# FFN part: the apply step of the spec0 normalisation moved from the end of spec1a into the chunks of spec1b

A Trainium2 kernel in raw Bass, reviewed for correctness before it was run.

## The reference

~~~python
import numpy as np
import jax
import jax.numpy as jnp
def _softmax(x, axis=-1):
    return jax.nn.softmax(x, axis=axis)
def _gelu(x):
    return jax.nn.gelu(x, approximate=True)
def _silu(x):
    return jax.nn.silu(x)
def _sigmoid(x):
    return jax.nn.sigmoid(x)
def _layernorm(x, axis=-1, eps=1e-05):
    m = jnp.mean(x, axis=axis, keepdims=True)
    v = jnp.var(x, axis=axis, keepdims=True)
    return (x - m) / jnp.sqrt(v + eps)
def _scatter_add(tgt, idx, src, axis=0):
    return tgt.at[idx].add(src)
def _segment_sum(src, seg, n):
    return jax.ops.segment_sum(src, seg, n)
kernel_name = 'mk_perceiver_d1_seqx_r2_522e7c'
def setup_inputs(seed: int=0):
    np.random.seed(seed)
    _w = jnp.asarray
    def _rec_inputs():
        import jax
        import jax.numpy as jnp
        _rk = jax.random.key(seed)
        x = -0.0002928 + 1 * jax.random.normal(jax.random.fold_in(_rk, 1), (1, 256, 512), jnp.float32)
        _lenS = 256 - jax.random.randint(jax.random.fold_in(_rk, 7), (1,), 0, max(1, 256 // 4) + 1, jnp.int32)
        _lenS2 = 25088 - jax.random.randint(jax.random.fold_in(_rk, 8), (1,), 0, max(1, 25088 // 4) + 1, jnp.int32)
        _ctx_1024P = jax.random.normal(jax.random.fold_in(_rk, 11), (1, 16, 512), jnp.float32)
        _ctx_1024c = jax.random.dirichlet(jax.random.fold_in(_rk, 511), 0.3 * jnp.ones((16,), jnp.float32), (1, 25088))
        _ctx_1024t = jnp.einsum('bsk,bkd->bsd', _ctx_1024c, _ctx_1024P)
        _ctx_1024t = _ctx_1024t * jax.lax.rsqrt(jnp.mean(jnp.square(_ctx_1024t)) + 1e-12) * 0.953939
        ctx_1024 = -1.39393e-06 + 0.999914 * (_ctx_1024t + 0.3 * jax.random.normal(jax.random.fold_in(_rk, 611), (1, 25088, 512), jnp.float32))
        return (x, ctx_1024)
    x, ctx_1024 = _rec_inputs()
    def _L0_xattn_setup():
        import jax, jax.numpy as jnp
        import numpy as np
        NUM_HEADS = 16
        EPS = 1e-05
        def _layernorm(x, gamma, beta):
            mu = jnp.mean(x, axis=-1, keepdims=True)
            var = jnp.var(x, axis=-1, keepdims=True)
            return (x - mu) * jax.lax.rsqrt(var + EPS) * gamma + beta
        key = jax.random.key(seed)
        ks = jax.random.split(key, 10)
        B, L, C = (1, 2048, 512)
        D = C // NUM_HEADS
        s = 0.02
        return {'q': jax.random.normal(ks[0], (B, L, C), dtype=jnp.float32), 'k': jax.random.normal(ks[1], (B, L, C), dtype=jnp.float32), 'v': jax.random.normal(ks[2], (B, L, C), dtype=jnp.float32), 'Wq': jax.random.normal(ks[3], (C, C), dtype=jnp.float32) * s, 'Wk': jax.random.normal(ks[4], (C, C), dtype=jnp.float32) * s, 'Wv': jax.random.normal(ks[5], (C, C), dtype=jnp.float32) * s, 'gq': jnp.ones((D,), jnp.float32), 'bq': jnp.zeros((D,), jnp.float32), 'gk': jnp.ones((D,), jnp.float32), 'bk': jnp.zeros((D,), jnp.float32), 'Wp': jax.random.normal(ks[6], (C, C), dtype=jnp.float32) * s, 'bp': jnp.zeros((C,), jnp.float32)}
    _L0_xattn_all = _L0_xattn_setup()
    _L0_xattn_in = {k: v for k, v in _L0_xattn_all.items() if k in ('Wq', 'Wk', 'Wv', 'gq', 'bq', 'gk', 'bk', 'Wp', 'bp')}
    del _L0_xattn_all
    def _L0_attn_setup():
        import jax, jax.numpy as jnp
        import numpy as np
        B, L, E, H = (1, 2048, 512, 16)
        D = E // H
        EPS = 1e-06
        key = jax.random.key(seed)
        k1, k2, k3 = jax.random.split(key, 3)
        x = jax.random.normal(k1, (B, L, E), dtype=jnp.float32)
        qkv_w = jax.random.normal(k2, (E, 3 * E), dtype=jnp.float32) / np.sqrt(E)
        qkv_b = jnp.zeros((3 * E,), dtype=jnp.float32)
        out_w = jax.random.normal(k3, (E, E), dtype=jnp.float32) / np.sqrt(E)
        out_b = jnp.zeros((E,), dtype=jnp.float32)
        return {'x': x, 'qkv_w': qkv_w, 'qkv_b': qkv_b, 'out_w': out_w, 'out_b': out_b}
    _L0_attn_all = _L0_attn_setup()
    _L0_attn_in = {k: v for k, v in _L0_attn_all.items() if k in ('qkv_w', 'qkv_b', 'out_w', 'out_b')}
    del _L0_attn_all
    def _L0_ffn_setup():
        import jax, jax.numpy as jnp
        import numpy as np
        B, S, H, F, E, K = (2, 1024, 512, 2048, 8, 2)
        def _ln(x, g, b, eps=1e-05):
            m = jnp.mean(x, axis=-1, keepdims=True)
            v = jnp.var(x, axis=-1, keepdims=True)
            return (x - m) / jnp.sqrt(v + eps) * g + b
        def _gelu(x):
            return jax.nn.gelu(x, approximate=False)
        key = jax.random.key(seed)
        ks = jax.random.split(key, 12)
        F2 = F // 2
        return {'hidden_states': jax.random.normal(ks[0], (B, S, H), jnp.float32), 'ln_g': jnp.ones((H,), jnp.float32), 'ln_b': jnp.zeros((H,), jnp.float32), 'router_w': jax.random.normal(ks[1], (H, E), jnp.float32) * 0.01, 'up_W': jax.random.normal(ks[2], (E, H, F), jnp.float32) * 0.02, 'up_b': jnp.zeros((E, F), jnp.float32), 'down_W': jax.random.normal(ks[3], (E, F, H), jnp.float32) * 0.02, 'down_b': jnp.zeros((E, H), jnp.float32), 'spec0_W': jax.random.normal(ks[4], (2, F, F), jnp.float32) * 0.02, 'spec0_b': jnp.zeros((2, F), jnp.float32), 'ln0_g': jnp.ones((2, F), jnp.float32), 'ln0_b': jnp.zeros((2, F), jnp.float32), 'spec1a_W': jax.random.normal(ks[5], (2, F, F2), jnp.float32) * 0.02, 'spec1a_b': jnp.zeros((2, F2), jnp.float32), 'spec1b_W': jax.random.normal(ks[6], (2, F2, F), jnp.float32) * 0.02, 'spec1b_b': jnp.zeros((2, F), jnp.float32), 'ln1_g': jnp.ones((2, F), jnp.float32), 'ln1_b': jnp.zeros((2, F), jnp.float32), 'spec2_W': jax.random.normal(ks[7], (2, F, F), jnp.float32) * 0.02, 'spec2_b': jnp.zeros((2, F), jnp.float32)}
    _L0_ffn_all = _L0_ffn_setup()
    _L0_ffn_in = {k: v for k, v in _L0_ffn_all.items() if k in ('ln_g', 'ln_b', 'router_w', 'up_W', 'up_b', 'down_W', 'down_b', 'spec0_W', 'spec0_b', 'ln0_g', 'ln0_b', 'spec1a_W', 'spec1a_b', 'spec1b_W', 'spec1b_b', 'ln1_g', 'ln1_b', 'spec2_W', 'spec2_b')}
    del _L0_ffn_all
    return {'x': x, 'ctx_1024': ctx_1024, 'L0_xattn_Wq': _L0_xattn_in['Wq'], 'L0_xattn_Wk': _L0_xattn_in['Wk'], 'L0_xattn_Wv': _L0_xattn_in['Wv'], 'L0_xattn_gq': _L0_xattn_in['gq'], 'L0_xattn_bq': _L0_xattn_in['bq'], 'L0_xattn_gk': _L0_xattn_in['gk'], 'L0_xattn_bk': _L0_xattn_in['bk'], 'L0_xattn_Wp': _L0_xattn_in['Wp'], 'L0_xattn_bp': _L0_xattn_in['bp'], 'L0_attn_qkv_w': _L0_attn_in['qkv_w'], 'L0_attn_qkv_b': _L0_attn_in['qkv_b'], 'L0_attn_out_w': _L0_attn_in['out_w'], 'L0_attn_out_b': _L0_attn_in['out_b'], 'L0_ffn_ln_g': _L0_ffn_in['ln_g'], 'L0_ffn_ln_b': _L0_ffn_in['ln_b'], 'L0_ffn_router_w': _L0_ffn_in['router_w'], 'L0_ffn_up_W': _L0_ffn_in['up_W'], 'L0_ffn_up_b': _L0_ffn_in['up_b'], 'L0_ffn_down_W': _L0_ffn_in['down_W'], 'L0_ffn_down_b': _L0_ffn_in['down_b'], 'L0_ffn_spec0_W': _L0_ffn_in['spec0_W'], 'L0_ffn_spec0_b': _L0_ffn_in['spec0_b'], 'L0_ffn_ln0_g': _L0_ffn_in['ln0_g'], 'L0_ffn_ln0_b': _L0_ffn_in['ln0_b'], 'L0_ffn_spec1a_W': _L0_ffn_in['spec1a_W'], 'L0_ffn_spec1a_b': _L0_ffn_in['spec1a_b'], 'L0_ffn_spec1b_W': _L0_ffn_in['spec1b_W'], 'L0_ffn_spec1b_b': _L0_ffn_in['spec1b_b'], 'L0_ffn_ln1_g': _L0_ffn_in['ln1_g'], 'L0_ffn_ln1_b': _L0_ffn_in['ln1_b'], 'L0_ffn_spec2_W': _L0_ffn_in['spec2_W'], 'L0_ffn_spec2_b': _L0_ffn_in['spec2_b']}
def reference(x, ctx_1024, L0_xattn_Wq, L0_xattn_Wk, L0_xattn_Wv, L0_xattn_gq, L0_xattn_bq, L0_xattn_gk, L0_xattn_bk, L0_xattn_Wp, L0_xattn_bp, L0_attn_qkv_w, L0_attn_qkv_b, L0_attn_out_w, L0_attn_out_b, L0_ffn_ln_g, L0_ffn_ln_b, L0_ffn_router_w, L0_ffn_up_W, L0_ffn_up_b, L0_ffn_down_W, L0_ffn_down_b, L0_ffn_spec0_W, L0_ffn_spec0_b, L0_ffn_ln0_g, L0_ffn_ln0_b, L0_ffn_spec1a_W, L0_ffn_spec1a_b, L0_ffn_spec1b_W, L0_ffn_spec1b_b, L0_ffn_ln1_g, L0_ffn_ln1_b, L0_ffn_spec2_W, L0_ffn_spec2_b):
    import jax
    import jax.numpy as jnp
    def _L0_xattn_ref(q, k, v, Wq, Wk, Wv, gq, bq, gk, bk, Wp, bp):
        import jax, jax.numpy as jnp
        import numpy as np
        NUM_HEADS = 16
        EPS = 1e-05
        def _layernorm(x, gamma, beta):
            mu = jnp.mean(x, axis=-1, keepdims=True)
            var = jnp.var(x, axis=-1, keepdims=True)
            return (x - mu) * jax.lax.rsqrt(var + EPS) * gamma + beta
        B, Lq, C = q.shape
        Lk = k.shape[1]
        H = NUM_HEADS
        D = C // H
        scale = D ** (-0.5)
        qh = (q @ Wq.T).reshape(B, Lq, H, D).transpose(0, 2, 1, 3)
        kh = (k @ Wk.T).reshape(B, Lk, H, D).transpose(0, 2, 1, 3)
        vh = (v @ Wv.T).reshape(B, Lk, H, D).transpose(0, 2, 1, 3)
        qh = _layernorm(qh, gq, bq) * scale
        kh = _layernorm(kh, gk, bk)
        attn = jax.nn.sigmoid(jnp.einsum('bhqd,bhkd->bhqk', qh, kh))
        x = jnp.einsum('bhqk,bhkd->bhqd', attn, vh)
        x = x.transpose(0, 2, 1, 3).reshape(B, Lq, C)
        return x @ Wp.T + bp
    def _L0_attn_ref(x, qkv_w, qkv_b, out_w, out_b):
        import jax, jax.numpy as jnp
        import numpy as np
        B, L, E, H = (1, 2048, 512, 16)
        D = E // H
        EPS = 1e-06
        b, l, e = x.shape
        qkv = x @ qkv_w + qkv_b
        q, k, v = jnp.split(qkv, 3, axis=-1)
        q = q.reshape(b, l, H, D).transpose(0, 2, 1, 3)
        k = k.reshape(b, l, H, D).transpose(0, 2, 1, 3)
        v = v.reshape(b, l, H, D).transpose(0, 2, 1, 3)
        q_prime = jax.nn.elu(q) + 1.0
        k_prime = jax.nn.elu(k) + 1.0
        kv_prod = jnp.einsum('bhld,bhle->bhlde', k_prime, v)
        kv_cumsum = jnp.cumsum(kv_prod, axis=2)
        context = jnp.einsum('bhld,bhlde->bhle', q_prime, kv_cumsum)
        k_cumsum = jnp.cumsum(k_prime, axis=2)
        norm = jnp.einsum('bhld,bhld->bhl', q_prime, k_cumsum)
        output = context / (norm[..., None] + EPS)
        output = output.transpose(0, 2, 1, 3).reshape(b, l, e)
        return output @ out_w + out_b
    def _L0_ffn_ref(hidden_states, ln_g, ln_b, router_w, up_W, up_b, down_W, down_b, spec0_W, spec0_b, ln0_g, ln0_b, spec1a_W, spec1a_b, spec1b_W, spec1b_b, ln1_g, ln1_b, spec2_W, spec2_b):
        import jax, jax.numpy as jnp
        import numpy as np
        B, S, H, F, E, K = (2, 1024, 512, 2048, 8, 2)
        def _ln(x, g, b, eps=1e-05):
            m = jnp.mean(x, axis=-1, keepdims=True)
            v = jnp.var(x, axis=-1, keepdims=True)
            return (x - m) / jnp.sqrt(v + eps) * g + b
        def _gelu(x):
            return jax.nn.gelu(x, approximate=False)
        b, s, h = hidden_states.shape
        x = hidden_states.reshape(-1, h)
        nx = _ln(x, ln_g, ln_b)
        logits = nx @ router_w
        probs = jax.nn.softmax(logits, axis=-1)
        _, idx = jax.lax.top_k(probs, K)
        mask = jnp.sum(jax.nn.one_hot(idx, probs.shape[-1], dtype=probs.dtype), axis=1)
        w = probs * mask
        w = w / jnp.sum(w, axis=-1, keepdims=True)
        h1 = _gelu(jnp.einsum('th,ehf->etf', nx, up_W) + up_b[:, None, :])
        i0 = jnp.array([0, 4])
        i1 = jnp.array([1, 5])
        i2 = jnp.array([2, 6])
        s0 = _gelu(_ln(jnp.einsum('etf,efg->etg', h1[i0], spec0_W) + spec0_b[:, None, :], ln0_g[:, None, :], ln0_b[:, None, :]))
        t1 = _gelu(jnp.einsum('etf,efg->etg', h1[i1], spec1a_W) + spec1a_b[:, None, :])
        s1 = _ln(jnp.einsum('etg,egf->etf', t1, spec1b_W) + spec1b_b[:, None, :], ln1_g[:, None, :], ln1_b[:, None, :])
        s2 = _gelu(jnp.einsum('etf,efg->etg', h1[i2], spec2_W) + spec2_b[:, None, :])
        h2 = h1.at[i0].set(s0).at[i1].set(s1).at[i2].set(s2)
        out_e = jnp.einsum('etf,efh->eth', h2, down_W) + down_b[:, None, :]
        y = jnp.einsum('eth,te->th', out_e, w) + x
        return y.reshape(hidden_states.shape)
    x = x + _L0_xattn_ref(_layernorm(x, axis=-1), ctx_1024, ctx_1024, L0_xattn_Wq, L0_xattn_Wk, L0_xattn_Wv, L0_xattn_gq, L0_xattn_bq, L0_xattn_gk, L0_xattn_bk, L0_xattn_Wp, L0_xattn_bp)
    x = x + _L0_attn_ref(_layernorm(x, axis=-1), L0_attn_qkv_w, L0_attn_qkv_b, L0_attn_out_w, L0_attn_out_b)
    x = x + _L0_ffn_ref(_layernorm(x, axis=-1), L0_ffn_ln_g, L0_ffn_ln_b, L0_ffn_router_w, L0_ffn_up_W, L0_ffn_up_b, L0_ffn_down_W, L0_ffn_down_b, L0_ffn_spec0_W, L0_ffn_spec0_b, L0_ffn_ln0_g, L0_ffn_ln0_b, L0_ffn_spec1a_W, L0_ffn_spec1a_b, L0_ffn_spec1b_W, L0_ffn_spec1b_b, L0_ffn_ln1_g, L0_ffn_ln1_b, L0_ffn_spec2_W, L0_ffn_spec2_b)
    return x
_drawn_inputs = setup_inputs
def setup_inputs(seed=0):
    import zlib
    import numpy as np
    out = dict(_drawn_inputs(seed))
    spreads = {'L0_xattn_gq': (1.0, 0.2),
     'L0_xattn_bq': (0.0, 0.39),
     'L0_xattn_gk': (1.0, 0.2),
     'L0_xattn_bk': (0.0, 0.1),
     'L0_xattn_bp': (0.0, 0.8),
     'L0_attn_qkv_b': (0.0, 0.8),
     'L0_attn_out_b': (0.0, 0.8),
     'L0_ffn_ln_g': (1.0, 0.6),
     'L0_ffn_ln_b': (0.0, 0.8),
     'L0_ffn_up_b': (0.0, 0.8),
     'L0_ffn_down_b': (0.0, 0.8),
     'L0_ffn_spec0_b': (0.0, 0.1),
     'L0_ffn_ln0_g': (1.0, 0.2),
     'L0_ffn_ln0_b': (0.0, 0.1),
     'L0_ffn_spec1a_b': (0.0, 0.8),
     'L0_ffn_spec1b_b': (0.0, 0.8),
     'L0_ffn_ln1_g': (1.0, 0.6),
     'L0_ffn_ln1_b': (0.0, 0.8),
     'L0_ffn_spec2_b': (0.0, 0.8)}
    factors = {'L0_attn_qkv_w': 8.0,
     'L0_attn_out_w': 8.0,
     'L0_ffn_router_w': 8.0,
     'L0_ffn_up_W': 8.0,
     'L0_ffn_down_W': 8.0,
     'L0_ffn_spec1a_W': 8.0,
     'L0_ffn_spec1b_W': 8.0,
     'L0_ffn_spec2_W': 8.0}
    for name, (base, spread) in spreads.items():
        noise = np.random.default_rng([zlib.crc32(name.encode()), seed]).standard_normal(out[name].shape)
        drawn = base * np.exp(spread * noise) if base else spread * noise
        out[name] = jnp.asarray(drawn.astype(out[name].dtype))
    for name, factor in factors.items():
        out[name] = (out[name] * factor).astype(out[name].dtype)
    return out
~~~

## The kernel before

This version passed the check below.

Parts that the change does not touch are left out, as marked.

~~~python
from contextlib import ExitStack
import concourse.bass as bass
from concourse import mybir
TOK, C, H, D = 256, 512, 16, 32
NK = 25088
P = 128
TT, CT = TOK // P, C // P
KT = NK // P
HG = P // D
NG = H // HG
F, E, HALVES = 2048, 8, 2
FT = F // P
UNROLL = 4
CHUNK = 2048
WR = 4
RAW = 2
LAYERS = [
    ("up0", "gelu", 4, "xn", "h1", 0, False),
    ("spec0", "norm", 16, "h1", "pre", 0, True),
    ("up1", "gelu", 4, "xn", "h1", 1, False),
    ("spec1a", "gelu", 16, "h1", "h2", 1, False),
    ("spec1b", "norm", 8, "h2", "pre", 1, True),
    ("down0", "down", 16, "h1", "y", 0, False),
    ("up2", "gelu", 4, "xn", "h2", 2, False),
    ("spec2", "gelu", 16, "h2", "h1", 2, True),
    ("down2", "down", 16, "h1", "y", 2, False),
    ("down1", "down", 16, "h2", "y", 1, False),
    ("up3", "gelu", 4, "xn", "h1", 3, True),
    ("down3", "down", 16, "h1", "y", 3, False),
]
OUT_TILES = {"up0": 16, "up1": 16, "up2": 16, "up3": 16, "spec0": 16, "spec1a": 8, "spec1b": 16,
             "spec2": 16, "down0": 0, "down1": 0, "down2": 0, "down3": 0}
NORMS = ["spec0", "spec1b"]
NORM_OUT = {"spec0": "h1", "spec1b": "h2"}
STEPS = {
    ("up1", "second"): ("mean", "spec0"), ("up1", "end"): ("squares", "spec0"),
    ("spec1a", "four"): ("variance", "spec0"), ("spec1a", "end"): ("apply", "spec0"),
    ("down0", "second"): ("mean", "spec1b"), ("down0", "end"): ("squares", "spec1b"),
    ("up2", "end"): ("variance", "spec1b"), ("spec2", "end"): ("apply", "spec1b"),
}
NORM_AFTER = {layer: norm for (layer, _), (step, norm) in STEPS.items() if step == "apply"}
def layer_chunks(name, kt):
    return (E // HALVES) if name.startswith("down") else OUT_TILES[name] * kt * P // CHUNK
ROOT_STEPS = 4
ROOT_OPS = 3 + 3 * ROOT_STEPS
CHUNKS = {n: layer_chunks(n, kt) for n, _, kt, *_ in LAYERS}
CHUNKS_HALF = sum(CHUNKS.values())
TILES_HALF = sum(OUT_TILES.values())
EARLY = {n: max(0, OUT_TILES[n] - CHUNKS[n]) for n in CHUNKS}
EARLY_HALF = sum(EARLY.values())
CHUNK_BASE, FILL_BASE, EARLY_BASE, STAGE_BASE = {}, {}, {}, {}
_stage = 0
for _n, _kind, _kt, _src, _dst, _e, _last in LAYERS:
    CHUNK_BASE[_n] = sum(CHUNKS[m] for m in CHUNK_BASE)
    FILL_BASE[_n] = sum(OUT_TILES[m] for m in FILL_BASE)
    EARLY_BASE[_n] = sum(EARLY[m] for m in EARLY_BASE)
    for _m in ([_n] if _kind == "gelu" else []) + ([NORM_AFTER[_n]] if _n in NORM_AFTER else []):
        STAGE_BASE[_m] = _stage
        _stage += OUT_TILES[_m]
SOURCE = {"spec0": "up0", "spec1a": "up1", "spec1b": "spec1a", "spec2": "up2",
          "down0": "spec0", "down1": "spec1b", "down2": "spec2", "down3": "up3"}
COLS, BIAS_COLS = {}, 0
for _n, _per in (("up_b", 4 * FT), ("spec0_b", FT), ("ln0_g", FT), ("ln0_b", FT), ("spec1a_b", 8),
                 ("spec1b_b", FT), ("ln1_g", FT), ("ln1_b", FT), ("spec2_b", FT)):
    COLS[_n] = (BIAS_COLS, _per)
    BIAS_COLS += 2 * _per
BIAS = {"up0": ("up_b", 0), "up1": ("up_b", 1), "up2": ("up_b", 2), "up3": ("up_b", 3),
        "spec0": ("spec0_b", 0), "spec1a": ("spec1a_b", 0), "spec1b": ("spec1b_b", 0),
        "spec2": ("spec2_b", 0)}
def perceiver_block(nc, a, out, NKT=KT):
    f32, f32r = mybir.dt.float32, mybir.dt.float32r
    ALU, ACT, AX = mybir.AluOpType, mybir.ActivationFunctionType, mybir.AxisListType.X
    nq = (NKT - 4) // UNROLL
    life = ExitStack()
    with life:
        def sb(name, shape, dt=f32, scope=life):
            return scope.enter_context(nc.sbuf_tensor(name, shape, dt))
        def ps(name, shape, scope):
            return scope.enter_context(nc.psum_tensor(name, shape, f32))
        def sem(name):
            return life.enter_context(nc.semaphore(name))
# ... lines 82 to 139 left out
        ident_r = sb("ident_r", [P, P], f32r, attn)
        psum_a = ExitStack()
        o_ps = ps("o_ps", [P, NG, TOK], psum_a)
        kv_ps = ps("kv_ps", [P, 2, C], psum_a)
        s_ps = ps("s_ps", [P, HG, TOK], psum_a)
        t_ps = ps("t_ps", [P, 2, C], psum_a)
        psum_a.close()
        attn.close()
        mid = ExitStack()
        o_t = sb("o_t", [P, NG, TOK], f32, mid)
        qkv = sb("qkv", [P, TT, 3 * C], f32, mid)
        qk_min = sb("qk_min", [P, TT, 2 * C], f32, mid)
        qk_max = sb("qk_max", [P, TT, 2 * C], f32, mid)
        ones = sb("ones", [P, D], f32, mid)
        qk_t = sb("qk_t", [P, 2, NG, TOK], f32, mid)
        mid_t = sb("mid_t", [P, CT, TOK], f32, mid)
        causal = sb("causal", [P, TOK + P], f32, mid)
        masked = [sb(f"masked{i}", [P, TOK + P], f32, mid) for i in range(8)]
        norm = sb("lin_norm", [P, CT, TOK], f32, mid)
        mid.close()
        early.close()
        psum_m = ExitStack()
        pm = ps("pm", [P, 4, 512], psum_m)
        po = ps("po", [P, 4, 512], psum_m)
        psum_m.close()
        ffn = ExitStack()
        hid = {n: (sb(f"{n}_hi", [P, FT, TOK], f32r, ffn), sb(f"{n}_lo", [P, FT, TOK], f32r, ffn))
               for n in ("h1", "h2")}
        pre = sb("pre", [P, FT, TOK], f32, ffn)
        stage = [sb(f"stage{i}", [P, TOK], f32, ffn) for i in range(4)]
        sq = [sb(f"sq{i}", [P, 4, TOK], f32, ffn) for i in range(2)]
        hid["xn"] = (sb("xn_hi", [P, CT, TOK], f32r, ffn), sb("xn_lo", [P, CT, TOK], f32r, ffn))
        gate = sb("gate", [P, E, TOK], f32, ffn)
        gate_t = sb("gate_t", [E, TOK], f32, ffn)
        gate_parts = sb("gate_parts", [E, 2, TOK], f32r, ffn)
        pick = sb("pick", [E, E], f32r, ffn)
        mean_w = sb("mean_w", [P, P], f32, ffn)
# ... lines 177 to 186 left out
        def as_rows(t):
            return t.rearrange("p a b -> p (a b)").rearrange("p (t c) -> p t c", t=TT)
        nx_t, nx = pre[:, 0:CT], as_rows(pre[:, 8:12])
        cmp = [pre[:, 4 + i, 0:TT * E * E].rearrange("p (t e f) -> p t e f", t=TT, e=E) for i in range(2)]
        q_turned_in = [s_ps[:], t_ps[:].rearrange("p a (b c) -> p (a b) c", b=2)]
        raw_in = [sem(f"raw_in{i}") for i in range(4)]
# ... lines 193 to 205 left out
        f_read = sem("f_read")
        h_hi_made, h_made = sem("h_hi_made"), sem("h_made")
        pre_summed, mean_made = sem("pre_summed"), sem("mean_made")
        mean_copied, centred = sem("mean_copied"), sem("centred")
        sq_made, sq_summed, var_made = sem("sq_made"), sem("sq_summed"), sem("var_made")
        root_step, scaled = sem("root_step"), sem("scaled")
        applied = sem("applied")
        done = sem("done")
        def wait(eng, s, v):
            if not isinstance(v, int) or v > 0:
                eng.wait_ge(s, v)
        def n_of(it, r, per=1, more=0):
            if isinstance(it, int):
                return per * (4 * it + r) + more
            return it * (4 * per) + (per * r + more)
        def is_first(it, r, t):
            return isinstance(it, int) and 4 * it + r == t
        def at(half, per_half, q, per_q, more):
            v = half * per_half + more
            return v if isinstance(q, int) and q == 0 else v + q * per_q
        def one(t, i):
            return t[:, i] if isinstance(i, int) else t[:, bass.ds(i, 1)].rearrange("p o t -> p (o t)")
        def per_row(ap2, n):
            return ap2.unsqueeze(2).to_broadcast([ap2.shape[0], ap2.shape[1], n])
        def repeat(ap2, n):
            return ap2.unsqueeze(1).to_broadcast([ap2.shape[0], n, ap2.shape[1]])
        def quads(eng, name, kt):
            n = layer_chunks(name, kt) // 4
            if n <= 2:
                yield from range(n)
            else:
                with eng.Fori(0, n) as q:
                    yield q
        block = life.enter_context(nc.Block())
        @block.sync
        def _(sp):
            for name, dst in (("x", x), ("wq", wq), ("wk", wk), ("wv", wv), ("head_vecs", head_vecs)):
                sp.dma_start(dst[:], a[name]).then_inc(once(name + "_in"), 16)
            def load_ctx(it, r):
                wait(sp, ctx_lo_made, n_of(it, r, 1, -3))
                t = n_of(it, r)
                tile = a["ctx"][t] if isinstance(t, int) else \
                    a["ctx"][bass.ds(t, 1)].rearrange("o p n -> (o p) n")
                sp.dma_start(raw[r][:].rearrange("p a b -> p (a b)"), tile).then_inc(raw_in[r], 16)
            for r in range(4):
                load_ctx(0, r)
            for i in range(RAW):
                sp.dma_start(w_raw[i][:], a["w"][i]).then_inc(w_in[i], 16)
            for name, dst in (("bias_rows", rows), ("out_w", out_w), ("ln_rows", lnv),
                              ("router_w", router_w), ("down_b", down_b), ("bias_cols", vec)):
                sp.dma_start(dst[:], a[name]).then_inc(once(name + "_in"), 16)
            sp.wait_ge(once("q4_made"), NG)
# ... lines 258 to 274 left out
        def _(pool):
# ... lines 276 to 294 left out
            link(g.affine_select(out=c3, in_=c3, compare_op=ALU.is_ge, fill=0.0, base=D - 1,
                                 pattern=[[D, HG], [0, D]], channel_multiplier=-1))
            g.tensor_tensor(centre[:], centre[:], ident[:], ALU.add).then_inc(once("consts"), 1)
            for i in range(2):
                link(g.memset(k_hl[i][:].bitcast(f32), 0.0))
# ... lines 300 to 330 left out
            pool.wait_ge(once("bias_rows_in"), 16)
            g.tensor_tensor(x[:], x[:], repeat(rows[:, 0], TT), ALU.add).then_inc(once("x_offset"), 1)
            pool.wait_ge(once("attention_done"), 2)
            link(g.memset(causal[:], 1.0))
# ... lines 335 to 340 left out
            pool.wait_ge(once("x1n_made"), TT)
            g.tensor_tensor(x[:], x[:], repeat(rows[:, 1], TT), ALU.add).then_inc(once("x1_offset"), 1)
            pool.wait_ge(once("x2_made"), TT)
            link(g.memset(mean_w[:], 1.0 / F))
# ... lines 345 to 351 left out
            def low_tiles(half, dst, base):
                def make(q):
                    for i in range(4):
                        pool.wait_ge(h_hi_made, at(half, TILES_HALF, q, 4, base + i + 1))
                        hi, lo = (one(t, q * 4 + i) for t in hid[dst])
                        g.tensor_tensor(lo, stage[i][:], hi.bitcast(f32), ALU.subtract)\
                            .then_inc(h_made, 1)
                return make
            with pool.Fori(0, HALVES) as half:
# ... lines 361 to 371 left out
        def _(act):
            s = nc.scalar
            def sigmoid(it, r, grp):
                act.wait_ge(s_made, n_of(it, r, NG, grp + 1))
                act.wait_ge(av_made, n_of(it, r, NG, grp + 1))
                s.activation(probs[grp][:], s_ps[:], ACT.Sigmoid).then_inc(probs_made, 1)
            def copy_turned(it, r, grp):
                act.wait_ge(t_made, n_of(it, r, NG, grp + 1))
                wait(act, s_made, n_of(it, r, NG, grp - 3))
                pairs = t_ps[:, grp % 2, 0:HG // 2 * P].rearrange("p (n k) -> p n k", n=HG // 2)
                s.activation(kT[grp][0:P // 2, :, 1], pairs[P // 2:P], ACT.Copy).then_inc(kt_odd_made, 1)
                s.activation(kT[grp][P // 2:P, :, 1], pairs[P // 2:P], ACT.Copy).then_inc(kt_odd_made, 1)
            def square(it, r):
                act.wait_ge(k_made, n_of(it, r, 1, 1))
                wait(act, k_sum_made, n_of(it, r))
                s.activation(k_sq[:].rearrange("p h d -> p (h d)"), kv_ps[:, 0], ACT.Square,
                             scale=float(D) ** -0.5).then_inc(k_sq_made, 1)
                wait(act, k_normed, n_of(it, r))
                s.activation(k_c[:].rearrange("p h d -> p (h d)"), kv_ps[:, 0], ACT.Copy)\
                    .then_inc(k_kept, 1)
            def step(it, r, keys=True):
                if not (is_first(it, r, 0) or is_first(it, r, 1)):
                    sigmoid(it, r - 2, 2)
# ... lines 395 to 406 left out
            step(0, 1)
            with act.Fori(0, nq) as it:
                for r in range(2, 6):
                    step(it, r)
# ... lines 411 to 415 left out
            sigmoid(nq, 3, 3)
            act.wait_ge(av_made, NG * (NKT + 1))
            s.activation(o_t[:, 2:4], o_ps[:, 2:4], ACT.Copy).then_inc(once("attention_done"), 1)
            def high(half, q, base, i):
                act.wait_ge(w_in[i % RAW], at(half, 8 * CHUNKS_HALF, q, 32, 8 * base + 16 * (i // 2 + 1)))
                act.wait_ge(w_used, at(half, CHUNKS_HALF, q, 4, base + i + 1))
                s.activation(w_hi[i][:], w_raw[i % RAW][:], ACT.Copy).then_inc(w_hi_made, 1)
            high(0, 0, 0, 0)
            high(0, 0, 0, 1)
            for i in range(TT):
                act.wait_ge(once("qk_min_made"), i + 1)
                s.activation(qk_min[:, i], qk_min[:, i], ACT.Exp).then_inc(once("qk_exp"), 1)
            high(0, 0, 0, 2)
            high(0, 0, 0, 3)
            act.wait_ge(once("logits_less_max"), 1)
            s.activation(rt[:, 1], rt[:, 0], ACT.Exp).then_inc(once("router_exp"), 1)
            act.sem_inc(f_read, 4)
            act.wait_ge(once("bias_cols_in"), 16)
            def column(key, half, q, per_q, more):
                first, per = COLS[key]
                i = at(half, per, q, per_q, first + more)
                return vec[:, i:i + 1] if isinstance(i, int) else vec[:, bass.ds(i, 1)]
            with act.Fori(0, HALVES) as half:
                for name, kind, kt, src, dst, e, last in LAYERS:
                    per = OUT_TILES[name] // layer_chunks(name, kt)
                    for q in quads(act, name, kt):
                        for i in range(4):
                            for j in range(per):
                                n = i * per + j
                                slot = n % 4
                                if j < per - 1:
                                    act.wait_ge(f_made, at(half, EARLY_HALF, q, 4 * (per - 1),
                                                           EARLY_BASE[name] + i * (per - 1) + j + 1))
                                else:
                                    act.wait_ge(w_used, at(half, CHUNKS_HALF, q, 4,
                                                           CHUNK_BASE[name] + i + 1 + 4))
                                bias = column(BIAS[name][0], half, q, 4 * per, BIAS[name][1] * FT + n)
                                if kind == "gelu":
                                    act.wait_ge(h_made, at(half, TILES_HALF, q, 4 * per,
                                                           STAGE_BASE[name] + n + 1))
                                    s.activation(stage[slot][:], f_ps[:, slot, 0:TOK], ACT.Gelu,
                                                 bias=bias).then_inc(f_read, 1)
                                else:
                                    s.activation(one(pre, q * (4 * per) + n), f_ps[:, slot, 0:TOK],
                                                 ACT.Identity, bias=bias).then_inc(f_read, 1)
                            high(half, q, CHUNK_BASE[name] + 4, i)
                    step, norm = STEPS.get((name, "end"), (None, None))
                    if step == "squares":
                        k0 = NORMS.index(norm)
                        for k in range(4):
                            act.wait_ge(centred, half * 8 + (4 * k0 + k + 1))
                            if k >= 2:
                                act.wait_ge(sq_summed, half * 8 + (4 * k0 + k - 1))
                            s.activation(sq[k % 2][:], pre[:, 4 * k:4 * k + 4], ACT.Square)\
                                .then_inc(sq_made, 1)
                    if step == "apply":
                        k0 = NORMS.index(norm)
                        with act.Fori(0, 4) as q:
                            act.wait_ge(scaled, at(half, 8, q, 1, 4 * k0 + 1))
                            for i in range(4):
                                act.wait_ge(h_made, at(half, TILES_HALF, q, 4, STAGE_BASE[norm] + i + 1))
                                s.activation(stage[i][:], one(pre, q * 4 + i),
                                             ACT.Gelu if k0 == 0 else ACT.Identity,
                                             bias=column(f"ln{k0}_b", half, q, 4, i),
                                             scale=column(f"ln{k0}_g", half, q, 4, i))\
                                    .then_inc(applied, 1)
        @block.vector
        def _(dve):
            v = nc.vector
            own, count = sem("dve_own"), [0]
            def link(ins):
                count[0] += 1
                ins.then_inc(own, 1)
                dve.wait_ge(own, count[0])
                return ins
            def low(half, q, base, i):
                dve.wait_ge(w_hi_made, at(half, CHUNKS_HALF, q, 4, base + i + 1))
                v.tensor_tensor(w_lo[i][:], w_raw[i % RAW][:], w_hi[i][:].bitcast(f32), ALU.subtract)\
                    .then_inc(w_lo_made, 1)
            def row_stats(src, tag):
                for i in range(TT):
                    link(v.bn_stats(row_stat[:, i], src[:, i]))
                    link(v.bn_aggr(row_mean[:, i], row_stat[:, i]))
                v.tensor_scalar(stat[:, 3, 0:TT], row_mean[:, :, 1], 1e-5, None, ALU.add)\
                    .then_inc(once(tag + "_var"), 1)
                dve.wait_ge(once(tag + "_dev"), 1)
            def layernorm_rows(dst, src, tag):
                row_stats(src, tag)
                for i in range(TT):
                    v.tensor_scalar(dst[:, i], src[:, i], row_mean[:, i, 0:1], stat[:, 2, i:i + 1],
                                    ALU.subtract, ALU.mult).then_inc(once(tag + "n_made"), 1)
            def layernorm(dst, src, cen, sqr, eps, tag, meanwhile):
                n, w = dst.shape[1], dst.shape[2]
                link(v.tensor_reduce(stat[:, 1, 0:n], src, AX, ALU.add))
                link(v.tensor_scalar(stat[:, 0, 0:n], stat[:, 1, 0:n], 1.0 / w, None, ALU.mult))
                link(v.tensor_tensor(cen, src, per_row(stat[:, 0, 0:n], w), ALU.subtract))
                dve.sem_inc(once(tag + "_read"), 1)
                link(v.tensor_tensor(sqr, cen, cen, ALU.mult))
                link(v.tensor_reduce(stat[:, 1, 0:n], sqr, AX, ALU.add))
                v.tensor_scalar(stat[:, 3, 0:n], stat[:, 1, 0:n], 1.0 / w, eps, ALU.mult, ALU.add)\
                    .then_inc(once(tag + "_var"), 1)
                meanwhile()
# ... lines 518 to 536 left out
            def sum_squares(it, r):
                dve.wait_ge(k_sq_made, n_of(it, r, 1, 1))
                v.tensor_reduce(k_var[:, 0], k_sq[:], AX, ALU.add).then_inc(k_sum_made, 1)
            def normalise(it, r):
                dve.wait_ge(k_kept, n_of(it, r, 1, 1))
# ... lines 542 to 544 left out
            def split_keys(it, r):
# ... lines 546 to 550 left out
                v.tensor_tensor(lo, k_n[:], hi.bitcast(f32), ALU.subtract).then_inc(k_split, 1)
            def step(it, r, keys=True, more=True):
                if not is_first(it, r, 0):
                    normalise(it, r - 1)
# ... lines 555 to 622 left out
            for i in range(TT):
                dve.wait_ge(once("cross_made"), i + 1)
                link(v.tensor_tensor(x[:, i], x[:, i], pm[:, i], ALU.add))
            layernorm_rows(xn, x, "x1")
            for i in range(TT):
                dve.wait_ge(once("x1n_turned"), i + 1)
                v.tensor_copy(mid_t[:, :, i * P:(i + 1) * P],
                              po[:, i].rearrange("p (c t) -> p c t", c=CT)).then_inc(once("x1_t_made"), 1)
            low(0, 0, 0, 0)
            low(0, 0, 0, 1)
            for i in range(TT):
                dve.wait_ge(once("qkv_made"), i + 1)
                link(v.tensor_tensor(qkv[:, i], pm[:, 0:3].rearrange("p a b -> p (a b)"),
                                     rows[:, 2:5].rearrange("p a b -> p (a b)"), ALU.add))
                dve.sem_inc(once("qkv_copied"), 1)
                v.tensor_scalar(qk_min[:, i], qkv[:, i, 0:2 * C], 0.0, None, ALU.min)\
                    .then_inc(once("qk_min_made"), 1)
                link(v.tensor_scalar(qk_max[:, i], qkv[:, i, 0:2 * C], 0.0, None, ALU.max))
                dve.wait_ge(once("qk_exp"), i + 1)
                v.tensor_tensor(qk_max[:, i], qk_max[:, i], qk_min[:, i], ALU.add)\
                    .then_inc(once("qk_made"), 1)
            for i in range(TT):
                dve.wait_ge(once("qk_turned"), i + 1)
                for k in range(2):
                    v.tensor_copy(qk_t[:, k, :, i * P:(i + 1) * P],
                                  po[:, 2 * i + k].rearrange("p (g t) -> p g t", g=NG))\
                        .then_inc(once("qk_t_made"), 1)
            dve.wait_ge(once("mid_consts"), 1)
            for h in range(H):
                dve.wait_ge(once("lin_scores"), h + 1)
                wait(dve, once("lin_used"), h // HG - 1)
                v.tensor_tensor(masked[h % 8][:], pm[:, h % 4, 0:TOK + P], causal[:], ALU.mult)\
                    .then_inc(once("lin_masked"), 1)
            for grp in range(NG):
                dve.wait_ge(once("lin_used"), grp + 1)
                values, weights = po[:, grp, 0:TOK], po[:, grp, TOK:2 * TOK]
                link(v.tensor_scalar(norm[:, grp], weights, 1e-6, None, ALU.add))
                link(v.reciprocal(norm[:, grp], norm[:, grp]))
                v.tensor_tensor(mid_t[:, grp], values, norm[:, grp], ALU.mult)\
                    .then_inc(once("lin_t_made"), 1)
            low(0, 0, 0, 2)
            low(0, 0, 0, 3)
            dve.wait_ge(once("x1_offset"), 1)
            for i in range(TT):
                dve.wait_ge(once("self_made"), i + 1)
                v.tensor_tensor(x[:, i], x[:, i], pm[:, 2 + i], ALU.add).then_inc(once("x2_made"), 1)
            dve.wait_ge(once("x2_made"), TT)
            layernorm_rows(xn, x, "x2")
            dve.wait_ge(once("x2n_made"), TT)
            row_stats(xn, "nx")
            dve.wait_ge(once("ln_rows_in"), 16)
            for i in range(TT):
                link(v.scalar_tensor_tensor(nx[:, i], xn[:, i], row_mean[:, i, 0:1], lnv[:, 0],
                                            ALU.subtract, ALU.mult))
                v.scalar_tensor_tensor(nx[:, i], nx[:, i], stat[:, 2, i:i + 1], lnv[:, 1],
                                       ALU.mult, ALU.add).then_inc(once("nx_made"), 1)
            for i in range(TT):
                dve.wait_ge(once("nx_turned"), i + 1)
# ... lines 681 to 691 left out
            dve.wait_ge(once("router_exp"), 1)
            link(v.tensor_reduce(rt[:, 2, :, 0], rt[:, 1], AX, ALU.add))
            link(v.reciprocal(rt[:, 2, :, 1], rt[:, 2, :, 0]))
            link(v.tensor_tensor(rt[:, 3], rt[:, 1], per_row(rt[:, 2, :, 1], E), ALU.mult))
            dve.wait_ge(once("router_consts"), 1)
            v.tensor_copy(pick[:], ident[0:E, 0:E])
# ... lines 698 to 721 left out
            dve.wait_ge(once("gates_copied"), 2)
            def high_tile(half, q, per_q, name, dst, e, last, n):
                if name in NORMS:
                    dve.wait_ge(applied, at(half, 2 * FT, q, per_q, FT * e + n + 1))
                else:
                    dve.wait_ge(f_read, at(half, TILES_HALF, q, per_q, FILL_BASE[name] + n + 1 + 4))
                tile, high = stage[n % 4][:], one(hid[dst][0], q * per_q + n)
                if last:
                    factor = one(gate, half * (E // 2) + e)
                    v.tensor_tensor(high, tile, factor, ALU.mult)
                    v.tensor_tensor(tile, tile, factor, ALU.mult).then_inc(h_hi_made, 1)
                else:
                    v.tensor_copy(high, tile).then_inc(h_hi_made, 1)
            def free(half, dst, name):
                order = [l[0] for l in LAYERS]
                k = order.index(name)
# ... lines 738 to 741 left out
                else:
                    end = CHUNK_BASE[readers[-1]] + CHUNKS[readers[-1]]
                    dve.wait_ge(w_used, half * end + 4)
                    return
                dve.wait_ge(w_used, half * CHUNKS_HALF + (4 + end))
            def normalisation(half, what):
                if what is None:
# ... lines 749 to 752 left out
                if step == "mean":
                    dve.wait_ge(mean_made, half * 2 + (k0 + 1))
                    v.tensor_copy(moment[:, 0], m_ps[:, 0, 0:TOK]).then_inc(mean_copied, 1)
                    dve.wait_ge(mean_copied, half * 2 + (k0 + 1))
                    for k in range(4):
                        part = pre[:, 4 * k:4 * k + 4]
                        v.tensor_tensor(part, part, repeat(moment[:, 0], 4), ALU.subtract)\
                            .then_inc(centred, 1)
                if step == "squares":
                    for k in range(4):
                        dve.wait_ge(sq_made, half * 8 + (4 * k0 + k + 1))
                        v.tensor_reduce(sums[:, 1 + k], sq[k % 2][:].rearrange("p f t -> p t f"), AX,
                                        ALU.add).then_inc(sq_summed, 1)
                if step == "variance":
                    done_before = [ROOT_OPS * k0]
                    def follow(ins):
                        done_before[0] += 1
                        ins.then_inc(root_step, 1)
                        dve.wait_ge(root_step, half * (2 * ROOT_OPS) + done_before[0])
                    i32 = mybir.dt.int32
                    dve.wait_ge(var_made, half * 2 + (k0 + 1))
                    follow(v.tensor_scalar(var, m_ps[:, 1, 0:TOK], 1e-5, None, ALU.add))
                    follow(v.tensor_scalar(root.bitcast(i32), var.bitcast(i32), 1, None,
                                           ALU.logical_shift_right))
                    follow(v.tensor_scalar(root.bitcast(i32), root.bitcast(i32), -1.0,
                                           float(0x5F3759DF), ALU.mult, ALU.add))
                    for _ in range(ROOT_STEPS):
                        follow(v.scalar_tensor_tensor(scratch, root, -0.5, root, ALU.mult, ALU.mult))
                        follow(v.tensor_tensor(scratch, scratch, var, ALU.mult))
                        follow(v.scalar_tensor_tensor(root, scratch, 1.5, root, ALU.add, ALU.mult))
                    for k in range(4):
                        part = pre[:, 4 * k:4 * k + 4]
                        v.tensor_tensor(part, part, repeat(root, 4), ALU.mult).then_inc(scaled, 1)
                if step == "apply":
                    after = next(layer for layer, n in NORM_AFTER.items() if n == norm)
                    with dve.Fori(0, 4) as q:
                        free(half, NORM_OUT[norm], after)
                        for i in range(4):
                            high_tile(half, q, 4, norm, NORM_OUT[norm], k0, True, i)
            with dve.Fori(0, HALVES) as half:
                for name, kind, kt, src, dst, e, last in LAYERS:
                    per = OUT_TILES[name] // layer_chunks(name, kt)
                    for q in quads(dve, name, kt):
                        if kind == "gelu":
                            free(half, dst, name)
                        for i in range(4):
                            if kind == "gelu":
                                for j in range(per):
                                    high_tile(half, q, 4 * per, name, dst, e, last, i * per + j)
                            low(half, q, CHUNK_BASE[name] + 4, i)
                            if i == 1:
                                normalisation(half, STEPS.get((name, "second")))
                        if isinstance(q, int) and q == 0:
                            normalisation(half, STEPS.get((name, "four")))
                    if kind == "norm":
                        dve.wait_ge(f_read, half * TILES_HALF + (FILL_BASE[name] + FT + 4))
                        v.tensor_reduce(sums[:, 0], pre[:].rearrange("p f t -> p t f"), AX, ALU.add)\
                            .then_inc(pre_summed, 1)
                    normalisation(half, STEPS.get((name, "end")))
            link(v.tensor_tensor(x[:], x[:], xn[:], ALU.add))
            dve.wait_ge(w_used, 4 + HALVES * CHUNKS_HALF)
            v.tensor_tensor(x[:], x[:], y_ps[:], ALU.add).then_inc(once("result"), 1)
        @block.tensor
        def _(pe):
            t = nc.tensor
            def turn_rows(dst, src_rows, made, turned):
                for i in range(TT):
                    pe.wait_ge(once(made), i + 1)
                    for c in range(CT):
# ... lines 822 to 825 left out
            for c in range(CT):
                for b in range(CT):
                    dst = (t_ps[:, c % 2, b * P:(b + 1) * P] if c < 2 else
                           o_ps[:, 2 * (c % 2) + b // 2, (b % 2) * P:(b % 2 + 1) * P])
                    ins = t.matmul(dst, wk[:, b, c * P:(c + 1) * P], centre[:], start=True, stop=True)
            ins.then_inc(once("wk_centred"), 1)
            turn_rows(lambda c, i: s_ps[:, c, i * P:(i + 1) * P], xn, "xn_made", "xn_turned")
# ... lines 833 to 880 left out
            QUARTER, BEFORE = 6, 4
            def step(it, r, project_it=True):
                for q in range(4):
                    a0, a1 = QUARTER * q, QUARTER * (q + 1)
# ... lines 885 to 1016 left out
            def moments(half, what):
                step, norm = what or (None, None)
                k0 = NORMS.index(norm) if norm else 0
                if step == "mean":
                    pe.wait_ge(pre_summed, half * 2 + (k0 + 1))
                    t.matmul(m_ps[:, 0, 0:TOK], mean_w[:], sums[:, 0], start=True, stop=True)\
                        .then_inc(mean_made, 1)
                if step == "variance":
                    for k in range(4):
                        pe.wait_ge(sq_summed, half * 8 + (4 * k0 + k + 1))
                        ins = t.matmul(m_ps[:, 1, 0:TOK], mean_w[:], sums[:, 1 + k], start=(k == 0),
                                       stop=(k == 3))
                    ins.then_inc(var_made, 1)
            with pe.Fori(0, HALVES) as half:
                for name, kind, kt, src, dst, e, last in LAYERS:
# ... lines 1032 to 1035 left out
                    def source(k):
                        if src != "xn":
                            made = STAGE_BASE[SOURCE[name]] + k + 1 + 4
                            pe.wait_ge(h_made, half * TILES_HALF + made)
                    for q in quads(pe, name, kt):
                        for i in range(4):
                            pe.wait_ge(w_lo_made, at(half, CHUNKS_HALF, q, 4, CHUNK_BASE[name] + i + 1))
                            if kind == "down":
                                hi, lo = (w[i][:].rearrange("p (f n) -> p f n", f=4) for w in (w_hi, w_lo))
# ... lines 1045 to 1051 left out
                            for j in range(per):
                                n = i * per + j
                                slot = n % 4
                                pe.wait_ge(f_read, at(half, TILES_HALF, q, 4 * per, FILL_BASE[name] + n + 1))
                                hi, lo = (w[i][:].rearrange("p (k n) -> p k n", k=kt) for w in (w_hi, w_lo))
                                cols = slice(j * P, (j + 1) * P)
# ... lines 1058 to 1072 left out
def kernel(**inputs):
# ... lines 1074 to 1122 left out
    given = {k: nc.dram_tensor(k + "_dram", v.shape, mybir.dt.from_np(v.dtype), kind="ExternalInput").ap()
             for k, v in arrays.items()}
    out = nc.dram_tensor("out_dram", (P, TT, C), mybir.dt.float32, kind="ExternalOutput").ap()
# ... lines 1126 to 1129 left out
~~~

## The change

The scale, bias and GELU that finish the spec0 normalisation used to run as one block after spec1a, while the tensor engine went on with little to hide it behind. The change deals those sixteen tiles out over the eight weight chunks of spec1b, two per chunk, on both the scalar and the vector engine. Each pair of `pre` tiles is consumed just before spec1b's own outputs replace it. A shared `apply` helper now serves both the spread form and the remaining block form for spec1b, and the linear-attention tensor is renamed `lin_norm` so that the vector program can use `norm` as a local name.

~~~diff
--- before.py
+++ after.py
@@ -33,9 +33,9 @@
 NORMS = ["spec0", "spec1b"]
 NORM_OUT = {"spec0": "h1", "spec1b": "h2"}
 STEPS = {
     ("up1", "second"): ("mean", "spec0"), ("up1", "end"): ("squares", "spec0"),
-    ("spec1a", "four"): ("variance", "spec0"), ("spec1a", "end"): ("apply", "spec0"),
+    ("spec1a", "four"): ("variance", "spec0"), ("spec1b", "spread"): ("apply", "spec0"),
     ("down0", "second"): ("mean", "spec1b"), ("down0", "end"): ("squares", "spec1b"),
     ("up2", "end"): ("variance", "spec1b"), ("spec2", "end"): ("apply", "spec1b"),
 }
 NORM_AFTER = {layer: norm for (layer, _), (step, norm) in STEPS.items() if step == "apply"}
@@ -154,9 +154,9 @@
         qk_t = sb("qk_t", [P, 2, NG, TOK], f32, mid)
         mid_t = sb("mid_t", [P, CT, TOK], f32, mid)
         causal = sb("causal", [P, TOK + P], f32, mid)
         masked = [sb(f"masked{i}", [P, TOK + P], f32, mid) for i in range(8)]
-        norm = sb("lin_norm", [P, CT, TOK], f32, mid)
+        lin_norm = sb("lin_norm", [P, CT, TOK], f32, mid)
         mid.close()
         early.close()
         psum_m = ExitStack()
         pm = ps("pm", [P, 4, 512], psum_m)
@@ -235,8 +235,13 @@
                 yield from range(n)
             else:
                 with eng.Fori(0, n) as q:
                     yield q
+        def spread_tiles(name, q, i):
+            if (name, "spread") not in STEPS:
+                return ()
+            per = FT // CHUNKS[name]
+            return range(per * (4 * q + i), per * (4 * q + i + 1))
         block = life.enter_context(nc.Block())
         @block.sync
         def _(sp):
             for name, dst in (("x", x), ("wq", wq), ("wk", wk), ("wv", wv), ("head_vecs", head_vecs)):
@@ -434,13 +439,23 @@
             def column(key, half, q, per_q, more):
                 first, per = COLS[key]
                 i = at(half, per, q, per_q, first + more)
                 return vec[:, i:i + 1] if isinstance(i, int) else vec[:, bass.ds(i, 1)]
+            def apply(half, q, norm, n):
+                k0 = NORMS.index(norm)
+                act.wait_ge(scaled, at(half, 8, q, 1, 4 * k0 + n // 4 + 1))
+                act.wait_ge(h_made, at(half, TILES_HALF, q, 4, STAGE_BASE[norm] + n + 1))
+                s.activation(stage[n % 4][:], one(pre, q * 4 + n),
+                             ACT.Gelu if k0 == 0 else ACT.Identity,
+                             bias=column(f"ln{k0}_b", half, q, 4, n),
+                             scale=column(f"ln{k0}_g", half, q, 4, n)).then_inc(applied, 1)
             with act.Fori(0, HALVES) as half:
                 for name, kind, kt, src, dst, e, last in LAYERS:
                     per = OUT_TILES[name] // layer_chunks(name, kt)
                     for q in quads(act, name, kt):
                         for i in range(4):
+                            for n in spread_tiles(name, q, i):
+                                apply(half, 0, STEPS[name, "spread"][1], n)
                             for j in range(per):
                                 n = i * per + j
                                 slot = n % 4
                                 if j < per - 1:
@@ -468,18 +483,11 @@
                                 act.wait_ge(sq_summed, half * 8 + (4 * k0 + k - 1))
                             s.activation(sq[k % 2][:], pre[:, 4 * k:4 * k + 4], ACT.Square)\
                                 .then_inc(sq_made, 1)
                     if step == "apply":
-                        k0 = NORMS.index(norm)
                         with act.Fori(0, 4) as q:
-                            act.wait_ge(scaled, at(half, 8, q, 1, 4 * k0 + 1))
                             for i in range(4):
-                                act.wait_ge(h_made, at(half, TILES_HALF, q, 4, STAGE_BASE[norm] + i + 1))
-                                s.activation(stage[i][:], one(pre, q * 4 + i),
-                                             ACT.Gelu if k0 == 0 else ACT.Identity,
-                                             bias=column(f"ln{k0}_b", half, q, 4, i),
-                                             scale=column(f"ln{k0}_g", half, q, 4, i))\
-                                    .then_inc(applied, 1)
+                                apply(half, q, norm, i)
         @block.vector
         def _(dve):
             v = nc.vector
             own, count = sem("dve_own"), [0]
@@ -655,11 +663,11 @@
                     .then_inc(once("lin_masked"), 1)
             for grp in range(NG):
                 dve.wait_ge(once("lin_used"), grp + 1)
                 values, weights = po[:, grp, 0:TOK], po[:, grp, TOK:2 * TOK]
-                link(v.tensor_scalar(norm[:, grp], weights, 1e-6, None, ALU.add))
-                link(v.reciprocal(norm[:, grp], norm[:, grp]))
-                v.tensor_tensor(mid_t[:, grp], values, norm[:, grp], ALU.mult)\
+                link(v.tensor_scalar(lin_norm[:, grp], weights, 1e-6, None, ALU.add))
+                link(v.reciprocal(lin_norm[:, grp], lin_norm[:, grp]))
+                v.tensor_tensor(mid_t[:, grp], values, lin_norm[:, grp], ALU.mult)\
                     .then_inc(once("lin_t_made"), 1)
             low(0, 0, 0, 2)
             low(0, 0, 0, 3)
             dve.wait_ge(once("x1_offset"), 1)
@@ -799,8 +807,13 @@
                             if kind == "gelu":
                                 for j in range(per):
                                     high_tile(half, q, 4 * per, name, dst, e, last, i * per + j)
                             low(half, q, CHUNK_BASE[name] + 4, i)
+                            for n in spread_tiles(name, q, i):
+                                norm = STEPS[name, "spread"][1]
+                                if n == 0:
+                                    free(half, NORM_OUT[norm], name)
+                                high_tile(half, 0, 4, norm, NORM_OUT[norm], NORMS.index(norm), True, n)
                             if i == 1:
                                 normalisation(half, STEPS.get((name, "second")))
                         if isinstance(q, int) and q == 0:
                             normalisation(half, STEPS.get((name, "four")))
~~~

## The check

The check is the build for the chip, then a run in the instruction-level simulator with its race detector on. The run must end, and the outputs must be finite and agree with the reference within bounds. The ways it can end:

A. it passes
B. a data race: two accesses to the same memory (SBUF, PSUM or DRAM) that nothing orders, a PSUM bank conflict among them
C. a semaphore race: a wait that different increments can meet, or an increment or clear that is not ordered with a wait and can change what the wait sees
D. deadlock or hang: instructions wait on each other for ever, whether the build finds the cycle, the simulator stops, or the run times out
E. NaN or inf turns up in an output or on the way
F. wrong values: finite, but they differ from the reference by more than the check allows
G. a read of memory that was never written or still holds another tile's data, or an access out of bounds
H. the build refuses the kernel: no space, an operand or instruction that the hardware rules do not allow, or a check of the builder such as low-precision accumulation
I. the chip stops the program with an error

## The review, before the run

**`pre`, the riskiest buffer.** spec1b writes the same `pre` tiles that the delayed apply still has to read.
- spec1b has 16·8·128/2048 = 8 chunks, so `quads` yields the Python integers 0 and 1, and `per` is 2.
- `spread_tiles` gives tiles 8q+2i and 8q+2i+1. The ACT writes go to `q * (4 * per) + n`, which is 8q+2i+j, the same two tiles.
- Both applies are issued before the `for j` loop, so each tile is read before it is overwritten.
- The read and the later write are both on ACT, with no semaphore between them. `high_tile` already holds this pattern on DVE: `v.tensor_tensor(high, tile, ...)`, then a write of `tile`. That passed, so an in-order write after read is accepted.
- DVE's scaling of part k is ordered by `4 * k0 + n // 4 + 1` on `scaled`, which covers the part holding tile n before ACT reads or replaces it.

**`stage` slots and tile numbering.** `NORM_AFTER` now maps spec1b to spec0.
- `STAGE_BASE` still comes out as up0 0, up1 16, spec1a 32, spec0 40, up2 56. The total is 120, equal to `TILES_HALF`.
- 40 is a multiple of 4, so slot n%4 agrees with the wait `STAGE_BASE[norm] + n + 1`. With the starting offset of 4, that wait means the tile four places earlier has been split.
- DVE issues spec1a's eight high tiles before any spec0 tile, so `h_hi_made` rises in stage order.

**`applied`.** There are 16 increments for spec0 and 16 for spec1b per half. DVE waits for `half*32 + n + 1`, with e = 0. The counts agree for both halves.

**`h1`.** PE reads it in spec1a, and DVE and Pool rewrite it in spec1b.
- `free(half, "h1", "spec1b")` runs at n == 0, and the last earlier reader of h1 is spec1a.
- ACT also waits on `w_used` for every spec1a chunk before it can apply, so the order holds twice.
- down0 reads h1 behind `h_made`, whose count for spec0 is unchanged.

**Deadlock.**
- ACT chunk c applies tiles 2c and 2c+1, which need the Pool splits of tiles 2c−4 and 2c−3. DVE makes those in chunk c−2.
- DVE chunk c−2 needs ACT's `high` and applies of chunk c−2, never of a later chunk.
- Chunks 0 and 1 need only spec1a tiles. Chunk 2 waits for 45 = 4+40+1, which is spec0 tile 0 from DVE chunk 0.
- PE chunk c needs `f_read` from ACT chunk c−2, and weights that DVE prepared four chunks earlier.
- `low` comes before the spread tiles on DVE, so `low` does not wait on the spread tiles that DVE makes in its own chunk. No cycle was found.

**Block form kept for spec1b.** `apply(half, q, norm, i)` has i < 4, so `n // 4` is 0. All its waits and indices equal the old ones. The `scaled` wait is only repeated.

**Indices.** With q = 0, `one(pre, n)` is static, and `column` gives half·16 + first + n with n ≤ 15. Both stay in range.

**Names.** Assigning `norm` inside the vector program makes it local there, so the old tensor name had to go. All three visible vector uses and the allocation are renamed. `normalisation` and `moments` bind their own `norm`.

**Numerics.** Function, scale, bias, gate factor and high/low split are unchanged. Every value is read before replacement, and spec1b's sum over `pre` still waits for all its `f_read` counts.

**Least trusted place.** The Pool loop over layers is not shown. It must make spec0's low tiles under spec1b, which is a `norm` layer and not a `gelu` layer. If the `NORM_AFTER` case sat inside a `gelu` test, those tiles would never be made and ACT would stop at its wait for 45. The module-level `STAGE_BASE` loop treats the two conditions separately, and the Pool loop very likely mirrors it. The hidden part of `free` deserves a smaller doubt, which the `w_used` chain through ACT covers.

Chances: A 0.87, B 0.04, C 0.01, D 0.04, E 0.005, F 0.015, G 0.005, H 0.01, I 0.005.

Forecast: A

## The result

The version failed with a data race.

~~~text
RaceCondition: Single-core race (core 0)
WRITE(pre) without proper synchronization with prior op READ(pre) which is Activation instruction #2845, but this WRITE is only synchronized with Activation instructions through #2843.
Prior Instruction I-1980 : ACT Activation out=[dt.float32@stage0_set:[[256, 128], [1, 256]]] in=[dt.float32@pre_set:[[4096, 128], [1, 256]], dt.float32@bias_cols_set:R[Activation_tmp_1972][[368, 128], [1, 1]], dt.float32@bias_cols_set:R[Activation_tmp_1978][[368, 128], [1, 1]], 0] func=ActivationFunctionType.Gelu  update:S[applied]++1
Current Instruction I-2007 : ACT Activation out=[dt.float32@pre_set:[[4096, 128], [1, 256]]] in=[dt.float32@f_ps_set:[[2048, 128], [1, 256]], dt.float32@bias_cols_set:R[Activation_tmp_2005][[368, 128], [1, 1]], 1, 0] func=ActivationFunctionType.Identity  update:S[f_read]++1
~~~

## The repair

A later version passed the same check. Against the failing version:

~~~diff
--- before.py
+++ after.py
@@ -465,18 +465,20 @@
                                     act.wait_ge(w_used, at(half, CHUNKS_HALF, q, 4,
                                                            CHUNK_BASE[name] + i + 1 + 4))
                                 bias = column(BIAS[name][0], half, q, 4 * per, BIAS[name][1] * FT + n)
                                 if kind == "gelu":
                                     act.wait_ge(h_made, at(half, TILES_HALF, q, 4 * per,
                                                            STAGE_BASE[name] + n + 1))
                                     s.activation(stage[slot][:], f_ps[:, slot, 0:TOK], ACT.Gelu,
                                                  bias=bias).then_inc(f_read, 1)
                                 else:
+                                    if (name, "spread") in STEPS:
+                                        act.wait_ge(applied, half * (2 * FT) + (q * (4 * per) + n + 1))
                                     s.activation(one(pre, q * (4 * per) + n), f_ps[:, slot, 0:TOK],
                                                  ACT.Identity, bias=bias).then_inc(f_read, 1)
                             high(half, q, CHUNK_BASE[name] + 4, i)
                     step, norm = STEPS.get((name, "end"), (None, None))
                     if step == "squares":
                         k0 = NORMS.index(norm)
                         for k in range(4):
                             act.wait_ge(centred, half * 8 + (4 * k0 + k + 1))
                             if k >= 2:
~~~

## Why

**The fault.** spec1b has `per` equal to 2. In its chunk i of quad q, ACT issues `apply` for tiles 8q+2i and 8q+2i+1, then the two Identity writes into the same `pre` tiles:

`s.activation(one(pre, q * (4 * per) + n), f_ps[:, slot, 0:TOK], ACT.Identity, bias=bias)`

`apply` reads `one(pre, q * 4 + n)` and raises `applied`. Nothing before the write waits for that count on ACT. The read and the write sit on one engine, and the change relied on issue order alone.

**Matching the message.** The prior instruction is a Gelu from `pre` into `stage0` that raises `applied`, so it is an apply with n % 4 = 0. The current instruction is an Identity from `f_ps` into `pre` that raises `f_read`, so it is a spec1b write. The overlapping write has j = 0 and takes the `f_made` branch.

The numbers fit chunk 0, tile 0. ACT's activations there run in this order:
- the Gelu of spec1a tile 7;
- the `high` copy that follows it;
- apply of tile 0;
- apply of tile 1;
- the write of tile 0.

The `f_made` wait reaches back through PE. PE's `source(k)` waits for `STAGE_BASE[SOURCE[name]] + k + 1 + 4`, which is 32 + 7 + 1 + 4 = 44 at k = 7. By then spec1a tile 7 is split, so its Gelu has finished. If that Gelu is #2843 and the copy #2844, then apply of tile 0 is #2845, two beyond what the write is ordered behind. The waits of the applies themselves reach less far: apply of tile 1 needs `h_made` 42, which reaches spec1a tile 5, and `scaled` 1, which DVE raises after spec1a's first quad of chunks. The call site of `source` is left out above, so this count is inferred. At chunk 2 the waits reach back only to the `high` copy of chunk 0 (`h_made` 45 needs spec0 tile 0, which DVE makes after `low` has waited for that copy), six activations before apply of tile 4, which does not fit.

**Why the old order passed.** All sixteen applies came before spec1b. Apply of tile 15 waited for `h_made` 40 + 12 + 3 + 1 = 56 (first half). With the starting offset of 4, that is 52 split tiles, up to spec0 tile 11. ACT had therefore already waited for applies 0 to 11 before its first spec1b write. The later writes follow waits on PE tiles that themselves need earlier `f_read` counts. Spreading the applies moved the write two instructions behind its read and removed that distance.

**The repair.** The one functional line is

`act.wait_ge(applied, half * (2 * FT) + (q * (4 * per) + n + 1))`

`applied` rises 32 per half, and spec0's applies are the first 16. In the first half the value 8q + n + 1 means that apply of tile 8q + n, the tile about to be overwritten, has completed. Both applies of the chunk are already issued when ACT reaches the wait, so the wait adds no deadlock. The guard `(name, "spread") in STEPS` limits it to spec1b. It is a real ordering on completion of the read, not a way round the check, and the version with it passed.

The `lin_norm` rename, the shared `apply` helper, the DVE spread loop and the `STEPS` entry stayed as they were. They are not the fault.

**Not settled.** DVE's pair in `high_tile` reads `tile` and then overwrites it with no wait between, and the check accepts that in the passing versions. Why the detector excuses that pair and not the ACT pair is not shown.

## On a chip

Harm on a chip looks unlikely, though no run shows it. The Trainium skill's page "ScalarE: Activation LUTs" puts the overlap of back-to-back ACTIVATEs at about 93 ns, and its timing formula gives more than 400 ns for the 256-element ACTIVATE that lies between the read of a tile and its overwrite (the second apply for the first tile of a chunk, the first write for the second). That is an inference from timing, not a guarantee of same-engine write-after-read order; the wait supplies one.

## The review in hindsight

The review found the exact place and dismissed it: "The read and the later write are both on ACT, with no semaphore between them." It then concluded "so an in-order write after read is accepted", from one DVE pair in `high_tile`. That step carried a result from one engine and one pair of instructions to another without a reason.

Two things gave cause for doubt. The kernel often waits on an engine's own increments: `link` does so after each instruction it wraps, and `dve.wait_ge(mean_copied, ...)` follows DVE's own copy. The latter guards a read after a write, so it shows that issue order is not trusted everywhere but does not settle the write-after-read case. And the review never asked what had ordered the old version's writes behind its reads. Working out the old apply of tile 15 gives 56 on `h_made`, hence applies 0 to 11 complete. The new order has no such wait: at the first write the waits reach spec1a's last Gelu and no apply.

The review's claim about `pre`, that each tile is read before it is overwritten, was shown for issue order; no wait established it for completion.

Its place of least trust, the Pool loop, proved sound: the repair leaves that loop as it was and passes. The counts for `STAGE_BASE`, `applied` and `h1` also stand.

## What to carry to other kernels

When a change moves a read close to a later write of the same buffer on the same engine, look for a wait that shows the read has completed; issue order alone did not satisfy the race detector here. Before moving such work, write down which waits ordered the old version, including those that came through other engines, and check that each survives the move. One unsynchronised pair that passes on one engine does not show that another pair is accepted. A wait on the reader's own completion count is a small cure; check that its value covers the read in question and that the reads it counts come earlier in the same engine's stream, so that the wait does not depend on work behind it.
